# A change to a kernel

A Trainium2 kernel in raw Bass. Each change is traced through the code before it is run; then its result is given, and at the end why.

## The inputs

The reference program's inputs, by name, type and shape:

~~~text
x: float32 [64, 128, 128]
adj: float32 [128, 128]
L0_gnn_W: float32 [128, 128]
L0_gnn_b_lin: float32 [128]
L0_gnn_b: float32 [128]
L0_ffn_Wg: float32 [8, 128]
L0_ffn_bg: float32 [8]
L0_ffn_W1: float32 [8, 512, 128]
L0_ffn_b1: float32 [8, 512]
L0_ffn_W2: float32 [8, 128, 512]
L0_ffn_b2: float32 [8, 128]
L1_gnn_Wg0: float32 [128, 128]
L1_gnn_bg0: float32 [128]
L1_gnn_Wg1: float32 [128, 128]
L1_gnn_bg1: float32 [128]
L1_gnn_Wih: float32 [4, 512, 128]
L1_gnn_Whh: float32 [4, 512, 128]
L1_gnn_bih: float32 [4, 512]
L1_gnn_bhh: float32 [4, 512]
L1_ffn_router_w: float32 [8, 128]
L1_ffn_w1: float32 [8, 128, 128]
L1_ffn_b1: float32 [8, 128]
L1_ffn_w2: float32 [8, 128, 128]
L1_ffn_b2: float32 [8, 128]
L2_gnn_W_lin: float32 [128, 128]
L2_gnn_W_val: float32 [128, 128]
L2_gnn_a: float32 [4, 32]
L2_gnn_W_out: float32 [128, 128]
L2_gnn_src: int32 [256]
L2_gnn_dst: int32 [256]
L2_ffn_gate_w: float32 [128, 16]
L2_ffn_gate_b: float32 [16]
L2_ffn_w1: float32 [16, 128, 256]
L2_ffn_b1: float32 [16, 256]
L2_ffn_w2: float32 [16, 256, 128]
L2_ffn_b2: float32 [16, 128]
L2_ffn_gamma: float32 [128]
L2_ffn_beta: float32 [128]
L3_gnn_W: float32 [3, 128, 128]
L3_gnn_bias: float32 [128]
L3_ffn_gate_w: float32 [128, 8]
L3_ffn_gate_b: float32 [8]
L3_ffn_W1: float32 [8, 128, 256]
L3_ffn_b1: float32 [8, 256]
L3_ffn_W2: float32 [8, 256, 128]
L3_ffn_b2: float32 [8, 128]
~~~

## The kernel

This version passes the check below. Parts that the changes do not touch are left out, as marked.

~~~python
from contextlib import ExitStack
import concourse.bass as bass
from concourse import mybir
P = 128
NB = 64
GB = 4
NG = NB // GB
COLS = GB * P
EPS = 1e-5
HALF = P // 2
ALU = mybir.AluOpType
ACT = mybir.ActivationFunctionType
# ... lines 13 to 20 left out
        self.n, self.odd, self.least = n, odd, least
# ... lines 22 to 33 left out
def over_groups(engine, group, count=NG):
    first, end = group_number(0), group_number(count - 1)
    group(first, None, first.next())
# ... lines 37 to 42 left out
def over_groups_wide(engine, group, count=NG, head=2, tail=2):
# ... lines 44 to 54 left out
def over_groups_ahead(engine, group, reach, count=NG):
# ... lines 56 to 86 left out
    def sem(self, name):
        s = self.ctx.enter_context(self.nc.semaphore(f"{self.tag}_{name}"))
        self.sems.append(s)
        return s
# ... lines 91 to 101 left out
def split_experts(nc, tag, chip, keep, raw_count, K, turned):
# ... lines 103 to 105 left out
    with Phase(nc, tag) as ph:
        turn = [ph.bank(f"turn{i}") for i in range(4)]
# ... lines 108 to 112 left out
        def source(c):
            return turn[c % 4][:, :] if turned else raw[:, c * COLS:(c + 1) * COLS]
        @block.tensor
        def _(pe):
            if turned:
                pe.wait_ge(chip.raw_loaded, raw_count)
                for c in range(CHUNKS):
# ... lines 120 to 122 left out
                    for b in range(GB):
                        mm = pe.transpose(tile_of(turn[c % 4], b), tile_of(raw[:, c * COLS:(c + 1) * COLS], b),
# ... lines 125 to 127 left out
        def _(scalar):
            scalar.wait_ge(chip.raw_loaded, raw_count)
            for c in range(CHUNKS):
                if turned:
                    scalar.wait_ge(w_turned, c + 1)
                scalar.activation(high[:, c * COLS:(c + 1) * COLS], source(c), ACT.Copy).then_inc(w_high, 1)
# ... lines 134 to 142 left out
def mixture(nc, tag, chip, split, tables, E, HT, act, weighting, residual):
    K = E * HT
    NH = 8
    SCALE, HALVES, DOWN = 1, 2, 5
    S_OUT, S_BACK, S_ADD, S_FINISH = DOWN, DOWN + 1, DOWN + 2, DOWN + 4
    if K > 8:
        S_BACK, S_ADD, S_FINISH = DOWN + 2, DOWN + 4, DOWN + 8
    U = K // 8
    if K < 32:
        LEAD = 2
        S_STATS, S_AGGREGATE, S_NORMAL = 0, U, 3 * U + U // 2
        S_TURN, S_TAKE, S_LOW, S_GATE, S_LOGITS, S_TOP, S_EXPERTS = U, 2 * U, 3 * U, 4 * U, 5 * U, 6 * U, 7 * U
        S_ROUTE, S_EXP, S_WEIGHTS, S_TAKE_WEIGHTS = (0, 2 * U, 3 * U, 4 * U, 4 * U + U // 2), U, 7 * U - 1, 8 * U - 1
    else:
        LEAD = 1
        S_STATS, S_AGGREGATE, S_NORMAL = 3, 5, 20
        S_TURN, S_TAKE, S_LOW, S_GATE, S_LOGITS, S_TOP, S_EXPERTS = 0, 1, 2, 4, 6, 7, 8
        S_ROUTE, S_EXP, S_WEIGHTS, S_TAKE_WEIGHTS = (10, 14, 16, 17, 18), 12, 24, 27
    POOLED = (1, 3, 5, 7)
    NS = 4
    THIRDS = 3 * E if 3 * E <= 32 else 96
    full = weighting != "pair"
    A_END = 2 + full
    B_END = A_END + 2
    C_END = B_END + 2
    D_END = C_END + 4 * (weighting == "renormed")
    STEPS = D_END + 7
    b1 = tables["b1"]
    layernorm = residual == "layernorm"
    x = chip.x
    def lows(k, pooled):
        mine = [i for i in range(NH) if (i in POOLED) == pooled]
        return k // NH * len(mine) + sum(i < k % NH for i in mine)
    def is_pooled(k):
        return k % NH in POOLED
    high, low = split
    held = NG if LEAD == 2 else 2
    xt_low_guard = nc.sbuf_tensor(f"{tag}_xt_low", [P, held * COLS], F32R, side="right")
    xt_low = xt_low_guard.__enter__()
    def turned(buf, g):
        return group_of(buf, g) if LEAD == 2 else buf[:, g.odd * COLS:(g.odd + 1) * COLS]
    with Phase(nc, tag) as ph:
        sb, bank, sem = ph.sb, ph.bank, ph.sem
        norm = Norm(ph, chip)
        xn = norm.xn
        xt_high = sb("xt_high", [P, held * COLS], F32R)
        xt = sb("xt", [P, COLS])
        selector = sb("selector", [3 * E, E * P], BF16)
        b2s = [sb(f"b2_{n}", [3 * E, P], BF16) for n in range(3)]
        logits = sb("logits", [P, GB, E])
        top = sb("top", [P, GB, 8])
        top_at = sb("top_at", [P, GB, 8], U32)
        top_atf = sb("top_atf", [P, GB, 2])
        shifted = sb("shifted", [P, GB, 2])
        pair = sb("pair", [P, GB, 2])
        if full:
            all_shifted = sb("all_shifted", [P, GB, E])
            all_exp = sb("all_exp", [P, GB, E])
        total = sb("total", [P, GB])
        inverse = sb("inverse", [P, GB])
        hot = sb("hot", [P, GB, 2, E])
        thirds = sb("thirds", [P, GB, THIRDS], BF16)
        scratches = [sb(f"scratch{i}", [P, 1]) for i in range(4)]
        own_weights = [sb(f"own_weights{i}", [3 * E, COLS], BF16) for i in range(2)]
        hid = [sb(f"hid{i}", [P, COLS]) for i in range(NS)]
        scaled = [sb(f"scaled{i}", [P, COLS]) for i in range(NS)]
        hid_high = [sb(f"hid_high{i}", [P, COLS], F32R) for i in range(NH)]
        hid_low = [sb(f"hid_low{i}", [P, COLS], F32R) for i in range(NH)]
        out_t = sb("out_t", [P, COLS])
        b2_left = out_t[0:3 * E, 0:P]
        if layernorm:
            normed = out_t
            mix_stats = sb("mix_stats", [P, GB, 6])
            mix_moments = sb("mix_moments", [P, GB, 2])
            mix_var = sb("mix_var", [P, GB])
            mix_rstd = sb("mix_rstd", [P, GB])
        up = [bank(f"up{i}") for i in range(UPS)]
        spread = [bank(f"spread{i}") for i in range(2)]
        down = [bank(f"down{i}") for i in range(2)]
        turn = bank("turn")
# ... lines 223 to 228 stand in the diff
        top_ready = sem("top_ready")
        top_at_ready = sem("top_at_ready")
        step = sem("step")
        exp_ready = sem("exp_ready")
        thirds_clear = sem("thirds_clear")
        thirds_turned = sem("thirds_turned")
        weights_ready = sem("weights_ready")
        selector_step = sem("selector_step")
        b2_step = sem("b2_step")
        up_ready = sem("up_ready")
        hid_ready = sem("hid_ready")
        scaled_ready = sem("scaled_ready")
        high_ready = sem("high_ready")
        low_ready = {False: sem("low_ready"), True: sem("low_ready_pool")}
        down_ready = sem("down_ready")
        spread_ready = sem("spread_ready")
        out_ready = sem("out_ready")
        back_ready = sem("back_ready")
        added = sem("added")
        if layernorm:
            mix_step = sem("mix_step")
            mix_rstd_step = sem("mix_rstd_step")
            mix_out = sem("mix_out")
        def wait_low(engine, g, k):
            p = is_pooled(k)
            engine.wait_ge(low_ready[p], g * lows(K, p) + (lows(k, p) + 1))
        def tiles(engine, stages, extra, prepare):
            def group(g, ahead):
                for k in range(K):
                    for stage, lag in stages:
                        if k >= lag:
                            stage(g, k - lag)
                        elif g.least:
                            stage(g.last(), K + k - lag)
                    if g.least:
                        extra(g.last(), k)
                    prepare(ahead, k)
            over_groups_ahead(engine, group, 3)
            end = group_number(NG - 1)
            for k in range(K):
                for stage, lag in stages:
                    if k < lag:
                        stage(end, K + k - lag)
                extra(end, k)
        block = nc.Block()
        block.__enter__()
        @block.tensor
        def _(pe):
            def turn_tokens(h):
# ... lines 278 to 283 stand in the diff
            def gate_products(h, weights_before):
                pe.wait_ge(xt_ready, h + 1)
                if weights_before is not None:
                    pe.wait_ge(weights_ready, weights_before)
                for b in range(GB):
                    mm = pe.matmul(small[:, b * E:(b + 1) * E], tile_of(xt, b), tables["gates"], start=True, stop=True)
                mm.then_inc(gate_ready, 1)
            def turn_weights(h, logits_before):
                pe.wait_ge(step, h * STEPS + STEPS)
                pe.wait_ge(logits_ready, logits_before)
                for b in range(GB):
                    mm = pe.transpose(tile_of(small[0:THIRDS, :].bitcast(BF16), b), thirds[:, b, :], chip.ident_bf[:, :])
                mm.then_inc(thirds_turned, 1)
            def prepare(ahead, k):
                one, lead = ahead(1), ahead(LEAD)
                if lead and k == S_TURN:
                    turn_tokens(lead)
                if lead and k == S_GATE:
                    gate_products(lead, lead - (LEAD - 1))
                if one and k == S_WEIGHTS:
                    turn_weights(one, one + LEAD if lead else NG)
            def first_product(g, k):
                if k >= UPS or g.least:
# ... lines 307 to 318 stand in the diff
                        pe.wait_ge(scaled_ready, (g * E + (e - 1)) * HT)
                    pe.matmul(spread[e % 2][:, :], selector[:, e * P:(e + 1) * P], own_weights[g.odd][:, :],
                              start=True, stop=True).then_inc(spread_ready, 1)
            def second_product(g, k):
                bank = down[g.odd][:, :]
                if k == 0:
                    if g.least >= 2:
                        pe.wait_ge(added, g - 1)
                    for n in range(3):
                        pe.matmul(bank, b2s[n][:, :], own_weights[g.odd][:, :], start=(n == 0), stop=False)
                    if residual != "plain":
                        pe.matmul(bank, chip.ident_r, turned(xt_high, g), start=False, stop=False)
                        pe.matmul(bank, chip.ident_r, turned(xt_low, g), start=False, stop=False)
                wait_low(pe, g, k)
                w = slice((K + k) * P, (K + k + 1) * P)
                n = k % NH
                pe.matmul(bank, high[:, w], hid_high[n][:, :], start=False, stop=False)
                pe.matmul(bank, high[:, w], hid_low[n][:, :], start=False, stop=False)
                pe.matmul(bank, low[:, w], hid_high[n][:, :], start=False, stop=(k == K - 1))\
                    .then_inc(down_ready, 1)
            def turn_back(g, k):
                if k == S_BACK:
                    pe.wait_ge(out_ready, g + 1)
# ... lines 342 to 350 stand in the diff
            if LEAD == 2:
                turn_tokens(second)
# ... lines 353 to 371 stand in the diff
                    scalar.activation(all_exp[:, :, :], all_shifted[:, :, :], ACT.Exp)
                scalar.activation(pair[:, :, :], shifted[:, :, :], ACT.Exp).then_inc(exp_ready, 1)
            def take_weights(h):
                scalar.wait_ge(thirds_turned, h + 1)
                if h.least >= 2:
                    scalar.wait_ge(spread_ready, (h - 1) * E)
                    scalar.wait_ge(down_ready, (h - 2) * K + 1)
                scalar.activation(own_weights[h.odd][:, :], small[0:3 * E, :].bitcast(BF16)[:, 0:COLS], ACT.Copy)\
                    .then_inc(weights_ready, 1)
            def prepare(ahead, k):
                one, lead = ahead(1), ahead(LEAD)
                if one and k == S_EXP:
                    exponentials(one)
                if lead and k == S_TAKE:
                    take_turned(lead)
                if one and k == S_TAKE_WEIGHTS:
                    take_weights(one)
            def high_half(g, k):
                scalar.wait_ge(scaled_ready, g * K + (k + 1))
                if k >= NH or g.least:
                    scalar.wait_ge(down_ready, g * K + (k - NH + 1))
                scalar.activation(hid_high[k % NH][:, :], scaled[k % NS][:, :], ACT.Copy).then_inc(high_ready, 1)
            def activate(g, k):
                scalar.wait_ge(up_ready, g * K + (k + 1))
                if k >= NS or g.least:
                    scalar.wait_ge(scaled_ready, g * K + (k - NS + 1))
                scalar.activation(hid[k % NS][:, :], up[k % UPS][:, :], act, bias=b1[:, k:k + 1])\
                    .then_inc(hid_ready, 1)
            def take_out(g, k):
                if k == S_OUT:
                    scalar.wait_ge(down_ready, g * K + K)
                    if g.least:
                        scalar.wait_ge(back_ready, g.n)
                        if layernorm:
                            scalar.wait_ge(mix_out, g * 3)
                    scalar.activation(out_t[:, :], down[g.odd][:, :], ACT.Copy).then_inc(out_ready, 1)
            first, second = group_number(0), group_number(1)
            take_turned(first)
            if LEAD == 2:
                take_turned(second)
            exponentials(first)
            take_weights(first)
            scalar.wait_ge(b2_step, 6)
            tiles(scalar, ((high_half, HALVES), (activate, 0)), take_out, prepare)
        @block.vector
        def _(dve):
            def split_b2():
                dve.tensor_copy(b2_left, tables["b2"]).then_inc(b2_step, 1)
                dve.wait_ge(b2_step, 1)
                for n in range(3):
                    dve.tensor_copy(b2s[n][:, :], b2_left).then_inc(b2_step, 1)
                    dve.wait_ge(b2_step, 2 * n + 2)
                    if n < 2:
                        dve.tensor_tensor(b2_left, b2_left, b2s[n][:, :], ALU.subtract).then_inc(b2_step, 1)
                        dve.wait_ge(b2_step, 2 * n + 3)
            def normalise(h):
# ... lines 428 to 433 stand in the diff
                    dve.wait_ge(step, (h - 1) * STEPS + A_END)
                dve.tensor_tensor(logits[:, :, :], small[:, 0:GB * E].rearrange("p (b e) -> p b e", b=GB),
                                  tables["gate_bias"].unsqueeze(1).to_broadcast([P, GB, E]), ALU.add)\
                    .then_inc(logits_ready, 1)
            def largest(h):
                wait_apart(dve, logits_ready, h + 1, scratches[0])
                for b in range(GB):
                    op = dve.max(top[:, b, :], logits[:, b, :])
                op.then_inc(top_ready, 1)
            def experts_of(h):
                wait_apart(dve, top_ready, h + 1, scratches[1])
                for b in range(GB):
                    op = dve.max_index(top_at[:, b, :], top[:, b, :], logits[:, b, :])
                op.then_inc(top_at_ready, 1)
            def over_pair(ap):
                return ap.unsqueeze(2).to_broadcast([P, GB, 2])
            def route(h, part):
                at = [{0: 0, 1: A_END, 2: B_END, 3: C_END, 4: D_END}[part]]
                def then(op):
                    op.then_inc(step, 1)
                    at[0] += 1
                def wait_steps():
                    dve.wait_ge(step, h * STEPS + at[0])
                if part == 0:
                    dve.wait_ge(top_at_ready, h + 1)
                    if h.least:
                        dve.wait_ge(step, h * STEPS)
                    then(dve.tensor_copy(top_atf[:, :, :], top_at[:, :, 0:2]))
                    if h.least:
                        dve.wait_ge(exp_ready, h.n)
                    if full:
                        then(dve.tensor_tensor(all_shifted[:, :, :], logits[:, :, :],
                                               top[:, :, 0:1].to_broadcast([P, GB, E]), ALU.subtract))
                    then(dve.tensor_tensor(shifted[:, :, :], top[:, :, 0:2],
                                           top[:, :, 0:1].to_broadcast([P, GB, 2]), ALU.subtract))
                if part == 1:
                    dve.wait_ge(exp_ready, h + 1)
                    then(dve.reduce_sum(total[:, :], (all_exp if full else pair)[:, :, :], AX.X))
                    wait_steps()
                    then(dve.reciprocal(inverse[:, :], total[:, :]))
                if part == 2:
                    wait_steps()
                    then(dve.tensor_tensor(pair[:, :, :], pair[:, :, :], over_pair(inverse[:, :]), ALU.mult))
                    then(dve.tensor_tensor(hot[:, :, :, :],
                                           chip.numbers[:, 0:E].unsqueeze(1).unsqueeze(1).to_broadcast([P, GB, 2, E]),
                                           top_atf[:, :, :].unsqueeze(3).to_broadcast([P, GB, 2, E]), ALU.is_equal))
                if part == 3 and weighting == "renormed":
                    wait_steps()
                    then(dve.reduce_sum(total[:, :], pair[:, :, :], AX.X))
                    wait_steps()
                    then(dve.tensor_scalar(total[:, :], total[:, :], 1e-12, None, ALU.max))
                    wait_steps()
                    then(dve.reciprocal(inverse[:, :], total[:, :]))
                    wait_steps()
                    then(dve.tensor_tensor(pair[:, :, :], pair[:, :, :], over_pair(inverse[:, :]), ALU.mult))
                if part == 4:
                    wait_steps()
                    then(dve.tensor_tensor(hot[:, :, :, :], hot[:, :, :, :],
                                           pair[:, :, :].unsqueeze(3).to_broadcast([P, GB, 2, E]), ALU.mult))
                    wait_steps()
                    left = hot[:, :, 0, :]
                    then(dve.tensor_tensor(left, left, hot[:, :, 1, :], ALU.add))
                    if h.least:
                        dve.wait_ge(thirds_turned, h.n)
                    for n in range(3):
                        third = thirds[:, :, n * E:(n + 1) * E]
                        wait_steps()
                        then(dve.tensor_copy(third, left))
                        if n < 2:
                            wait_steps()
                            then(dve.tensor_tensor(left, left, third, ALU.subtract))
            def prepare(ahead, k):
                one, lead, three = ahead(1), ahead(LEAD), ahead(3)
                if three and k == S_STATS:
                    norm.statistics(dve, three)
                if three and k == S_AGGREGATE:
                    norm.aggregate(dve, three)
                if three and k == S_NORMAL:
                    normalise(three)
# ... lines 513 to 518 stand in the diff
                    largest(lead)
                if lead and k == S_EXPERTS:
                    experts_of(lead)
            def scale(g, k):
                dve.wait_ge(hid_ready, g * K + (k + 1))
                if k % HT == 0:
                    dve.wait_ge(spread_ready, g * E + (k // HT + 1))
                if k >= NS or g.least:
                    wait_low(dve, g, k - NS)
                dve.tensor_tensor(scaled[k % NS][:, :], hid[k % NS][:, :], spread[k // HT % 2][:, :], ALU.mult)\
                    .then_inc(scaled_ready, 1)
            def low_half(g, k):
                if is_pooled(k):
                    return
                dve.wait_ge(high_ready, g * K + (k + 1))
                if k >= NH or g.least:
                    dve.wait_ge(down_ready, g * K + (k - NH + 1))
                dve.tensor_tensor(hid_low[k % NH][:, :], scaled[k % NS][:, :], hid_high[k % NH][:, :].bitcast(F32),
                                  ALU.subtract).then_inc(low_ready[False], 1)
            def add_out(g, k):
                if k == S_ADD and not layernorm:
                    dve.wait_ge(back_ready, g + 1)
                    dve.tensor_tensor(group_of(x, g), group_of(x, g), down[g.odd][:, :], ALU.add).then_inc(added, 1)
                if k == S_ADD and layernorm:
                    if g.least:
                        dve.wait_ge(mix_rstd_step, g * 2)
                    wait_apart(dve, back_ready, g + 1, scratches[2])
                    for b in range(GB):
                        op = dve.bn_stats(mix_stats[:, b, :], tile_of(down[g.odd], b))
                    op.then_inc(mix_step, 1)
                    wait_apart(dve, mix_step, g * 2 + 1, scratches[3])
                    for b in range(GB):
                        op = dve.bn_aggr(mix_moments[:, b, :], mix_stats[:, b, :])
                    op.then_inc(mix_step, 1)
                if k == S_FINISH and layernorm:
                    dve.wait_ge(mix_rstd_step, g * 2 + 2)
                    for b in range(GB):
                        op = dve.tensor_scalar(tile_of(normed, b), tile_of(down[g.odd], b),
                                               mix_moments[:, b, 0:1], mix_rstd[:, b:b + 1], ALU.subtract, ALU.mult)
                    op.then_inc(added, 1)
            first, second, third = (group_number(n) for n in range(3))
            norm.moments(dve, first)
# ... lines 561 to 566 stand in the diff
            largest(first)
            experts_of(first)
            dve.wait_ge(thirds_clear, 1)
            for part in range(5):
# ... lines 571 to 576 stand in the diff
            tiles(dve, ((scale, SCALE), (low_half, HALVES)), add_out, prepare)
        @block.gpsimd
# ... lines 579 to 584 stand in the diff
                if ahead(3) and k == S_AGGREGATE:
                    norm.deviation(pool, ahead(3))
                if ahead(LEAD) and k == S_LOW:
                    low_tokens(ahead(LEAD))
            def low_half(g, k):
                if not is_pooled(k):
                    return
                pool.wait_ge(high_ready, g * K + (k + 1))
                if k >= NH or g.least:
                    pool.wait_ge(down_ready, g * K + (k - NH + 1))
                pool.tensor_tensor(hid_low[k % NH][:, :], scaled[k % NS][:, :], hid_high[k % NH][:, :].bitcast(F32),
                                   ALU.subtract).then_inc(low_ready[True], 1)
            def outer_norm(g, k):
                if not layernorm:
                    return
                wide = by_graph(normed[:, :])
                if k == S_ADD + 1:
                    if g.least:
                        pool.wait_ge(added, g.n)
                    pool.wait_ge(mix_step, g * 2 + 2)
                    pool.tensor_tensor(mix_var[:, :], mix_moments[:, :, 1], chip.eps[:, :], ALU.add)\
                        .then_inc(mix_rstd_step, 1)
                    pool.wait_ge(mix_rstd_step, g * 2 + 1)
                    pool.tensor_tensor(mix_rstd[:, :], mix_var[:, :], chip.minus_half[:, :], ALU.pow)\
                        .then_inc(mix_rstd_step, 1)
                if k == S_FINISH + 1:
                    pool.wait_ge(added, g + 1)
                    pool.tensor_tensor(wide, wide, tables["gamma"].unsqueeze(1).to_broadcast([P, GB, P]),
                                       ALU.mult).then_inc(mix_out, 1)
                if k == S_FINISH + 5:
                    pool.wait_ge(mix_out, g * 3 + 1)
                    pool.tensor_tensor(wide, wide, tables["beta"].unsqueeze(1).to_broadcast([P, GB, P]),
                                       ALU.add).then_inc(mix_out, 1)
                if k == S_FINISH + 9:
                    pool.wait_ge(mix_out, g * 3 + 2)
                    xg = group_of(x, g)
                    pool.tensor_tensor(xg, xg, normed[:, :], ALU.add).then_inc(mix_out, 1)
            first, second, third = (group_number(n) for n in range(3))
            norm.deviation(pool, first)
            norm.deviation(pool, second)
            pool.memset(thirds[:, :, :], 0.0).then_inc(thirds_clear, 1)
            pool.memset(selector[:, :], 0.0).then_inc(selector_step, 1)
            rows = selector[:, :].rearrange("r (e p) -> r e p", p=P)
            for n in range(3):
                pool.wait_ge(selector_step, n + 1)
                pool.affine_select(out=rows, in_=rows, compare_op=ALU.not_equal, fill=1.0, base=-n * E,
                                   pattern=[[-1, E], [0, P]], channel_multiplier=1).then_inc(selector_step, 1)
            low_tokens(first)
            norm.deviation(pool, third)
            if LEAD == 2:
                low_tokens(second)
            tiles(pool, ((low_half, HALVES),), outer_norm, prepare)
        block.__exit__(None, None, None)
    xt_low_guard.__exit__(None, None, None)
class Norm:
    def __init__(self, ph, chip):
        self.x, self.minus_half, self.eps = chip.x, chip.minus_half, chip.eps
        self.scratch = ph.sb("scratch", [P, 1])
        self.stats, self.means, self.var_eps, self.rstd, self.xn = (
            [ph.sb(f"{name}{i}", shape) for i in range(2)] for name, shape in (
                ("stats", [P, GB, 6]), ("means", [P, GB, 2]), ("var_eps", [P, GB]), ("rstd", [P, GB]),
                ("xn", [P, COLS])))
        self.stats_step = ph.sem("stats_step")
        self.rstd_step = ph.sem("rstd_step")
        self.xn_ready = ph.sem("xn_ready")
    def moments(self, dve, h):
        self.statistics(dve, h)
        self.aggregate(dve, h)
    def statistics(self, dve, h):
        if h.least >= 2:
            dve.wait_ge(self.xn_ready, h - 1)
        for b in range(GB):
            op = dve.bn_stats(self.stats[h.odd][:, b, :], graph_of(self.x, h, b))
        op.then_inc(self.stats_step, 1)
    def aggregate(self, dve, h):
        stats, means = self.stats[h.odd], self.means[h.odd]
        wait_apart(dve, self.stats_step, h * 2 + 1, self.scratch)
        for b in range(GB):
            op = dve.bn_aggr(means[:, b, :], stats[:, b, :])
        op.then_inc(self.stats_step, 1)
# ... lines 665 to 681 left out
def attention(nc, chip, ins, load_next):
    with Phase(nc, "att") as ph:
# ... lines 684 to 686 left out
        xt = ph.sb("xt", [P, COLS])
# ... lines 688 to 697 left out
        turn, project, turn_h, scores, turn_p, mix = (ph.bank(n) for n in
                                                      ("turn", "project", "turn_h", "scores", "turn_p", "mix"))
        loaded = ph.sem("loaded")
        turn_ready = ph.sem("turn_ready")
        xt_ready = ph.sem("xt_ready")
# ... lines 703 to 722 left out
        def _(pe):
            def turn_tokens(h):
                pe.wait_ge(norm.xn_ready, h + 1)
                if h.least:
                    pe.wait_ge(xt_ready, h.n)
                for b in range(GB):
                    mm = pe.transpose(tile_of(turn, b), tile_of(xn[h.odd], b), chip.ident)
                mm.then_inc(turn_ready, 1)
            def projection(h):
                pe.wait_ge(xt_ready, h + 1)
                if h.least:
                    pe.wait_ge(ht_ready, h.n)
                pe.matmul(project[:, :], weight[:, :], xt[:, :], start=True, stop=True).then_inc(project_ready, 1)
# ... lines 736 to 780 left out
        def _(scalar):
            def take_turned(h):
                scalar.wait_ge(turn_ready, h + 1)
                if h.least:
                    scalar.wait_ge(project_ready, h.n)
                scalar.activation(xt[:, :], turn[:, :], ACT.Copy).then_inc(xt_ready, 1)
# ... lines 787 to 791 left out
            def take_turned_h(h):
# ... lines 793 to 795 left out
                scalar.activation(hn[h.odd][:, :], turn_h[:, :], ACT.Copy).then_inc(hn_ready, 1)
# ... lines 797 to 805 left out
            def take_probs(g):
# ... lines 807 to 809 left out
                scalar.activation(prob_t[:, :], turn_p[:, :], ACT.Copy).then_inc(prob_t_ready, 1)
            def group(g, ahead):
                one, two = ahead(1), ahead(2)
                exponentials(g)
                if two:
                    take_turned(two)
# ... lines 816 to 820 left out
            for n in range(2):
                take_turned(group_number(n))
# ... lines 823 to 826 left out
        def _(dve):
# ... lines 828 to 857 left out
            def normalise(h):
                if h.least >= 2:
                    dve.wait_ge(turn_ready, h - 1)
# ... lines 861 to 890 left out
def three_hops(nc, chip, ins, load_next):
    with Phase(nc, "hops") as ph:
# ... lines 893 to 946 left out
        def _(scalar):
            def group(g, ahead):
                for b in (0, 2):
                    take(scalar, lambda o, i: scalar.activation(o, i, ACT.Copy), near_ready, g, b)
# ... lines 951 to 1003 left out
def convolutions(nc, chip, ins, hidden, lstm_w, lstm_loaded):
    with Phase(nc, "conv") as ph:
# ... lines 1006 to 1012 left out
        first = ph.sb("first", [P, COLS])
        second = ph.sb("second", [P, COLS])
# ... lines 1015 to 1048 left out
        def _(pe):
# ... lines 1050 to 1061 left out
            def second_projection(g):
# ... lines 1063 to 1065 left out
                for b in range(GB):
                    mm = pe.matmul(tile_of(project1, b), tile_of(first, b), w1[:, :], start=True, stop=True)
                mm.then_inc(project1_ready, 1)
            def second_gathers(g):
# ... lines 1070 to 1072 left out
                for b in range(GB):
                    mm = pe.matmul(tile_of(gather1, b), tile_of(second, b), chip.adj_t[:, :], start=True, stop=True)
# ... lines 1075 to 1091 left out
        def _(scalar):
            def take_near(h):
# ... lines 1094 to 1096 left out
                scalar.activation(near[:, :], gather[:, :], ACT.Copy).then_inc(near_ready, 1)
            def take_first(h):
# ... lines 1099 to 1101 left out
                scalar.activation(first[:, :], first_sum[:, :], ACT.Relu).then_inc(first_ready, 1)
# ... lines 1103 to 1118 left out
        def _(dve):
# ... lines 1120 to 1129 left out
            def add_bias1(g):
# ... lines 1131 to 1133 left out
                dve.tensor_tensor(by_graph(second[:, :]), by_graph(project1[:, :]),
# ... lines 1135 to 1162 left out
def lstms(nc, chip, hidden, lstm_w, lstm_loaded, load_next):
    with Phase(nc, "lstm") as ph:
# ... lines 1165 to 1171 left out
        turned = ph.sem("turned")
        weights_ready = ph.sem("weights_ready")
        gate_ready = ph.sem("gate_ready")
# ... lines 1175 to 1216 left out
        def _(pe):
            pe.wait_ge(lstm_loaded, 32)
            for c in range(8):
                if c >= 8:
                    pe.wait_ge(weights_ready, c - 7)
# ... lines 1222 to 1224 left out
                mm.then_inc(turned, 1)
            pe.wait_ge(weights_ready, 8)
            def unit(p, graphs, pair, s, c, units, later, gates_before, opening):
# ... lines 1228 to 1232 left out
                for j in gates_of(s):
                    mm = pe.matmul(as_windows(gates[c][j], p, graphs), weight[:, ((p - 1) * 4 + j) * P:((p - 1) * 4 + j + 1) * P],
                                   windows(p, graphs, pair, c, s), start=True, stop=(s == 0))
                    if s == 0:
                        mm.then_inc(gate_ready, 1)
                if s:
                    pe.wait_ge(state_ready, units - 1)
                    for j in gates_of(s):
                        at = (16 + (p - 1) * 4 + j) * P
                        pe.matmul(columns(gates[c][j], p, graphs), weight[:, at:at + P], columns(state[c], p, graphs),
                                  start=False, stop=True).then_inc(gate_ready, 1)
# ... lines 1244 to 1251 left out
        def _(scalar):
            for c in range(8):
                scalar.wait_ge(turned, c + 1)
                scalar.activation(weight[:, c * COLS:(c + 1) * COLS], gates[c // 4][c % 4][:, :], ACT.Copy)\
                    .then_inc(weights_ready, 1)
            def unit(p, graphs, pair, s, c, units, later, gates_before, opening):
                if not (p == 1 and opening):
                    scalar.wait_ge(state_ready, units - 1)
                for n, j in enumerate(gates_of(s)):
                    scalar.wait_ge(gate_ready, gates_before + (n + 1))
# ... lines 1262 to 1295 left out
def add_hidden(nc, chip, hidden):
    with Phase(nc, "fold") as ph:
        copy = [ph.sb(f"copy{i}", [P, COLS]) for i in range(2)]
        turn = [ph.bank(f"turn{i}") for i in range(2)]
        copy_ready = ph.sem("copy_ready")
        turn_ready = ph.sem("turn_ready")
# ... lines 1302 to 1305 left out
        def _(scalar):
            def group(g, behind, ahead):
                if g.least >= 2:
                    scalar.wait_ge(turn_ready, g - 1)
                scalar.activation(copy[g.odd][:, :], group_of(hidden, g), ACT.Copy).then_inc(copy_ready, 1)
            over_groups_wide(scalar, group)
        @block.tensor
        def _(pe):
            def group(g, behind, ahead):
# ... lines 1315 to 1317 left out
                for b in range(GB):
                    mm = pe.transpose(tile_of(turn[g.odd], b), tile_of(copy[g.odd], b), chip.ident)
                mm.then_inc(turn_ready, 1)
            over_groups_wide(pe, group)
        @block.vector
        def _(dve):
            def group(g, behind, ahead):
                dve.wait_ge(turn_ready, g + 1)
                dve.tensor_tensor(group_of(chip.x, g), group_of(chip.x, g), turn[g.odd][:, :], ALU.add)\
# ... lines 1327 to 1488 left out
def edge_scores(nc, chip, t, load_next):
    with Phase(nc, "esco") as ph:
        norm = Norm(ph, chip)
        xn = norm.xn
        xt = ph.sb("xt", [P, COLS])
# ... lines 1494 to 1496 left out
        turn, queries, values, score = (ph.bank(n) for n in ("turn", "queries", "values", "score"))
        sums = [ph.bank(f"sums{i}") for i in range(2)]
        turn_ready = ph.sem("turn_ready")
        xt_ready = ph.sem("xt_ready")
# ... lines 1501 to 1523 left out
        def _(pe):
            def turn_tokens(h):
                pe.wait_ge(norm.xn_ready, h + 1)
                if h.least:
                    pe.wait_ge(xt_ready, h.n)
                for b in range(GB):
                    mm = pe.transpose(tile_of(turn, b), tile_of(xn[h.odd], b), chip.ident)
                mm.then_inc(turn_ready, 1)
            def project(h):
                pe.wait_ge(xt_ready, h + 1)
                if h.least:
                    pe.wait_ge(query_taken, h.n)
                for b in range(GB):
                    mm = pe.matmul(tile_of(queries, b), tile_of(xt, b), t.weights[:, 0:P], start=True, stop=True)
# ... lines 1538 to 1540 left out
                for b in range(GB):
                    mm = pe.matmul(tile_of(values, b), tile_of(xt, b), t.weights[:, P:2 * P], start=True, stop=True)
# ... lines 1543 to 1579 left out
        def _(scalar):
            def take_turned(h):
                scalar.wait_ge(turn_ready, h + 1)
                if h.least:
                    scalar.wait_ge(value_ready, h.n)
                scalar.activation(xt[:, :], turn[:, :], ACT.Copy).then_inc(xt_ready, 1)
            def take_query(h):
# ... lines 1587 to 1589 left out
                scalar.activation(query[:, :], queries[:, :], ACT.Copy).then_inc(query_taken, 1)
            def small(h):
                for i in range(2):
# ... lines 1593 to 1595 left out
                    scalar.activation(small_sum[i][:, :], sums[i][:, :], ACT.Copy, scale=LRELU).then_inc(small_ready, 1)
            def group(g, ahead):
                one, two = ahead(1), ahead(2)
                if two:
                    take_turned(two)
# ... lines 1601 to 1604 left out
            take_turned(group_number(0))
            take_query(group_number(0))
            take_turned(group_number(1))
# ... lines 1608 to 1611 left out
        def _(dve):
            def normalise(h):
                if h.least >= 2:
                    dve.wait_ge(turn_ready, h - 1)
# ... lines 1616 to 1652 left out
def edge_softmax(nc, chip, t):
    with Phase(nc, "esof") as ph:
# ... lines 1655 to 1662 left out
        turned, back, of_node, of_edge, sum_node, sum_edge = (ph.bank(n) for n in (
            "turned", "back", "of_node", "of_edge", "sum_node", "sum_edge"))
# ... lines 1665 to 1670 left out
        def _(pe):
            for r in range(2):
                for e in range(ET):
                    mm = pe.transpose(turned[:, r * EDGES + e * P:r * EDGES + (e + 1) * P],
# ... lines 1675 to 1702 left out
        def _(dve):
# ... lines 1704 to 1706 left out
            dve.tensor_copy(rows[:, :, :], tiles(turned)).then_inc(step, 1)
# ... lines 1708 to 1728 left out
def edge_sums(nc, chip, t):
    with Phase(nc, "esum") as ph:
# ... lines 1731 to 1775 left out
        def _(scalar):
            def group(g, ahead):
# ... lines 1778 to 1780 left out
                scalar.activation(summed[:, :], sums[:, :], ACT.Copy).then_inc(summed_ready, 1)
# ... lines 1782 to 1807 left out
def setup(nc, chip, ins, keep, x_from):
# ... lines 1809 to 1849 left out
    with Phase(nc, "setup") as ph:
# ... lines 1851 to 1854 left out
        turned, gates_turned, adj_turned = ph.bank("turned"), ph.bank("gates_turned"), ph.bank("adj_turned")
# ... lines 1856 to 1904 left out
        def _(pe):
# ... lines 1906 to 1908 left out
            pe.transpose(turned[:, 0:n_rows], rows[:, :], chip.ident[0:n_rows, 0:n_rows]).then_inc(turn_done, 1)
# ... lines 1910 to 1915 left out
        def _(dve):
            dve.wait_ge(turn_done, 5)
            dve.tensor_copy(chip.columns[:, :], turned[:, 0:n_rows]).then_inc(columns_ready, 1)
# ... lines 1919 to 1935 left out
def load_experts(engine, chip, w1, w2, turned):
    tiles = w1.shape[0] * w1.shape[2] // P if not turned else w1.shape[0] * w1.shape[1] // P
    first = chip.raw[:, 0:tiles * P].rearrange("p (e f) -> p e f", e=w1.shape[0])
    second = chip.raw[:, tiles * P:2 * tiles * P]
    if turned:
        first = chip.raw[:, 0:tiles * P].rearrange("p (r f) -> p r f", f=P)
        engine.dma_start(first, w1.rearrange("e (t h) d -> h (e t) d", h=P)).then_inc(chip.raw_loaded, 16)
        second = second.rearrange("p (e f) -> p e f", e=w2.shape[0])
        engine.dma_start(second, w2.rearrange("e d h -> d e h")).then_inc(chip.raw_loaded, 16)
    else:
        engine.dma_start(first, w1.rearrange("e d h -> d e h")).then_inc(chip.raw_loaded, 16)
        second = second.rearrange("p (r f) -> p r f", f=P)
        engine.dma_start(second, w2.rearrange("e (t h) d -> h (e t) d", h=P)).then_inc(chip.raw_loaded, 16)
EXPERTS = {"L0": ("L0_ffn_W1", "L0_ffn_W2", 8, 4, ACT.Relu, "pair", "plain", True),
# ... lines 1950 to 1952 left out
def program(nc, ins, out, layers=("G0", "L0", "G1", "L1", "G2", "L2", "G3", "L3")):
    with ExitStack() as keep:
# ... lines 1955 to 1962 left out
        for name in ("0", "1", "2", "3"):
            w1, w2, E, HT, act, weighting, residual, turned = EXPERTS["L" + name]
            raw = nc.sbuf_tensor(f"raw_experts{name}", [P, 2 * E * HT * P], F32, side="right")
            chip.raw = raw.__enter__()
            def load(engine, w1=w1, w2=w2, turned=turned):
                load_experts(engine, chip, ins[w1], ins[w2], turned)
# ... lines 1969 to 1977 left out
            if "L" + name in layers:
                with ExitStack() as halves:
                    split = split_experts(nc, "split" + name, chip, halves, count, E * HT, turned)
# ... lines 1981 to 2016 left out
~~~

## The check

Each version is built for the chip and then run in the instruction-level simulator with its race detector on. The run must end, and the outputs must be finite and agree with the reference within bounds. A version can fail by a data race, a semaphore race, a deadlock, NaN or inf, wrong values, a read of memory that it has not written, or a refusal by the build. The simulator fills memory that was never written with NaN and refuses most reads of bytes that still belong to an earlier tile.

## Change 1, to the kernel above

~~~diff
--- before.py
+++ after.py
@@ -223,6 +223,7 @@
         small = bank("small")
         turn_ready = sem("turn_ready")
         xt_ready = sem("xt_ready")
+        xt_high_ready = sem("xt_high_ready")
         xt_low_ready = sem("xt_low_ready")
         gate_ready = sem("gate_ready")
         logits_ready = sem("logits_ready")
@@ -278,6 +279,7 @@
                 pe.wait_ge(norm.xn_ready, h + 1)
                 if h.least:
                     pe.wait_ge(xt_ready, h.n)
+                    pe.wait_ge(xt_high_ready, h.n)
                 for b in range(GB):
                     mm = pe.transpose(tile_of(turn, b), tile_of(xn[h.odd], b), chip.ident)
                 mm.then_inc(turn_ready, 1)
@@ -307,12 +309,13 @@
                     pe.wait_ge(hid_ready, g * K + (k - UPS + 1))
                 if k == 0:
                     pe.wait_ge(xt_low_ready, g + 1)
-                    pe.wait_ge(weights_ready, g + 1)
                 w = slice(k * P, (k + 1) * P)
                 bank = up[k % UPS][:, :]
                 pe.matmul(bank, high[:, w], turned(xt_high, g), start=True, stop=False)
                 pe.matmul(bank, high[:, w], turned(xt_low, g), start=False, stop=False)
                 pe.matmul(bank, low[:, w], turned(xt_high, g), start=False, stop=True).then_inc(up_ready, 1)
+                if k == 0:
+                    pe.wait_ge(weights_ready, g + 1)
                 if k % HT == 0:
                     e = k // HT
                     if e >= 2 or g.least:
@@ -342,9 +345,6 @@
                     for b in range(GB):
                         mm = pe.transpose(tile_of(down[g.odd], b), tile_of(out_t, b), chip.ident)
                     mm.then_inc(back_ready, 1)
-            pe.wait_ge(selector_step, 4)
-            pe.wait_ge(b2_step, 6)
-            pe.wait_ge(thirds_clear, 1)
             first, second = group_number(0), group_number(1)
             turn_tokens(first)
             gate_products(first, None)
@@ -353,19 +353,18 @@
             turn_weights(first, 1)
             if LEAD == 2:
                 gate_products(second, 1)
+            pe.wait_ge(selector_step, 4)
+            pe.wait_ge(b2_step, 6)
             tiles(pe, ((first_product, 0), (second_product, DOWN)), turn_back, prepare)
         @block.scalar
         def _(scalar):
             def take_turned(h):
                 scalar.wait_ge(turn_ready, h + 1)
-                if h.least:
-                    scalar.wait_ge(gate_ready, h.n)
-                    scalar.wait_ge(xt_low_ready, h.n)
                 if h.least >= 2 and LEAD == 1:
                     scalar.wait_ge(up_ready, (h - 1) * K)
                     scalar.wait_ge(down_ready, (h - 2) * K + 1)
-                scalar.activation(xt[:, :], turn[:, :], ACT.Copy)
-                scalar.activation(turned(xt_high, h), turn[:, :], ACT.Copy).then_inc(xt_ready, 1)
+                    scalar.wait_ge(xt_low_ready, h - 1)
+                scalar.activation(turned(xt_high, h), turn[:, :], ACT.Copy).then_inc(xt_high_ready, 1)
             def exponentials(h):
                 scalar.wait_ge(step, h * STEPS + A_END)
                 if full:
@@ -428,6 +427,12 @@
                 if h.least >= 2:
                     dve.wait_ge(turn_ready, h - 1)
                 norm.normalise(dve, h)
+            def take_plain(h):
+                dve.wait_ge(turn_ready, h + 1)
+                if h.least:
+                    dve.wait_ge(gate_ready, h.n)
+                    dve.wait_ge(xt_low_ready, h.n)
+                dve.tensor_copy(xt[:, :], turn[:, :]).then_inc(xt_ready, 1)
             def take_logits(h):
                 dve.wait_ge(gate_ready, h + 1)
                 if h.least:
@@ -513,6 +518,8 @@
                 for part in range(5):
                     if one and k == S_ROUTE[part]:
                         route(one, part)
+                if lead and k == S_TAKE:
+                    take_plain(lead)
                 if lead and k == S_LOGITS:
                     take_logits(lead)
                 if lead and k == S_TOP:
@@ -561,6 +568,7 @@
             norm.moments(dve, second)
             normalise(first)
             normalise(second)
+            take_plain(first)
             split_b2()
             norm.moments(dve, third)
             take_logits(first)
@@ -571,6 +579,7 @@
                 route(first, part)
             normalise(third)
             if LEAD == 2:
+                take_plain(second)
                 take_logits(second)
                 largest(second)
                 experts_of(second)
@@ -579,6 +588,7 @@
         def _(pool):
             def low_tokens(h):
                 pool.wait_ge(xt_ready, h + 1)
+                pool.wait_ge(xt_high_ready, h + 1)
                 pool.tensor_tensor(turned(xt_low, h), xt[:, :], turned(xt_high, h).bitcast(F32),
                                    ALU.subtract).then_inc(xt_low_ready, 1)
             def prepare(ahead, k):
~~~

### Trace

1. The hunks, in order.
- Hunk 1 adds the semaphore `xt_high_ready`.
- Hunk 2: PE `turn_tokens` also waits on `xt_high_ready` before rewriting PSUM bank `turn`.
- Hunk 3: the `weights_ready` wait in `first_product` moves below the three `up` matmuls; touches `own_weights`, `spread`.
- Hunks 4 and 5: PE's waits on `selector_step` and `b2_step` move to just before `tiles`; its `thirds_clear` wait goes.
- Hunk 5, scalar part: `take_turned` loses the `xt` copy and the waits on `gate_ready` and `xt_low_ready` at `h.n`, gains `xt_low_ready` at `h - 1` for LEAD 1, and increments `xt_high_ready`.
- Hunk 6: new DVE `take_plain` copies `turn` to `xt`, increments `xt_ready`.
- Hunks 7 to 9: `take_plain` is called at `S_TAKE` and in the prologue.
- Hunk 10: pool `low_tokens` also waits on `xt_high_ready`.

2. Constants. L0 has E = 8, HT = 4, so K = 32, LEAD = 1, `held` = 2, S_TURN = 0, S_TAKE = 1, S_LOW = 2, S_GATE = 4. The other layers' entries are left out; the K < 32 branch (LEAD = 2) is traced with U as a symbol. `turn` is one bank, [128, 512] fp32, all four quadrants.

3. Operands of `take_plain`. `dve.tensor_copy(xt[:, :], turn[:, :])` has one PSUM input and an fp32 SBUF output; VectorE may read PSUM. PE writes `turn` in `turn_tokens(h)` before `turn_ready` reaches h + 1. The instruction is legal and reads written bytes. No buffer is added.

4. Is `turn` rewritten under a reader? `turn_tokens(h)` waits `xt_ready >= h.n` and `xt_high_ready >= h.n`. For h = 1 both are 1, for h = 8 both 8, for h = 15 both 15: the DVE copy and the scalar copy of group h - 1 have completed. Each semaphore has one incrementing engine, once per group. PE against the readers is closed by those two waits.

5. Are the two readers of `turn` ordered against each other? Before the change ScalarE made both copies. Now:
- scalar: `scalar.wait_ge(turn_ready, h + 1)`, then `scalar.activation(turned(xt_high, h), turn[:, :], ACT.Copy)`.
- DVE: `dve.wait_ge(turn_ready, h + 1)`, then `dve.tensor_copy(xt[:, :], turn[:, :])`.

At h = 0, `h.least` is 0, so each has only `turn_ready >= 1`. On ScalarE `take_turned(first)` is the first instruction of the block. On DVE it follows `norm.moments` and `normalise` of groups 0 and 1, where `h.least >= 2` is false; nothing printed there waits on ScalarE. The bodies of `norm.normalise` and `norm.deviation` are left out. No DVE line waits on `xt_high_ready`, and no scalar line now waits on `xt_ready`.

At h = 8 with LEAD = 1, DVE adds `gate_ready >= 8` and `xt_low_ready >= 8`, which imply the scalar copy of group 7 only. ScalarE adds `up_ready >= 224`, `down_ready >= 193`, `xt_low_ready >= 7`, all from earlier groups. Both copies sit at k = 1 of group 7. Before its copy DVE runs `scale(7, 0)`, waiting for `activate(7, 0)`, which ScalarE issues at k = 0, ahead of `take_turned`. Before its copy ScalarE runs `high_half(6, 31)`, waiting for `scale(6, 31)`, issued at DVE's k = 0, ahead of `take_plain`. No chain links the two copies; h = 15 is the same.

The Trainium skill, "PSUM — Partial Sum Buffer", states that two engines on one bank and quadrant at once raise `PSUM_COLLISION`, a ScalarE read against a VectorE read included, and that colliding readers mostly get wrong data. Both copies cover the whole bank and are released by one increment. This is an unordered bank conflict in every group, first at group 0.

6. The single buffer `xt`. Its readers are `gate_products` and `low_tokens`. The waits that left ScalarE reappear on the new writer: `dve.wait_ge(gate_ready, h.n)` and `dve.wait_ge(xt_low_ready, h.n)`. For h = 1 they demand gate 0 and low 0. Readers wait `xt_ready >= h + 1`, now raised by the DVE copy itself. Both directions hold.

7. `xt_high` and `xt_low`. With LEAD = 1, h = 2 reuses slot 0. ScalarE waits `up_ready >= 32` (all first products of group 0), `down_ready >= 1` (the residual matmuls of group 0 precede that increment, and that page states that matmuls complete in program order) and `xt_low_ready >= 1` (pool's read of slot 0). h = 1 takes the fresh slot 1. The pool write of `xt_low` slot 0 at h = 2 follows `xt_high_ready >= 3`, hence those same PE reads. PE's `xt_low_ready >= g + 1` implies `xt_high_ready >= g + 1` through the pool. With LEAD = 2 every group owns a slot, so no reuse arises.

8. The moved `weights_ready` wait. The `up` matmuls read `high`, `low`, `xt_high`, `xt_low`, never `own_weights`. The wait still precedes the `spread` matmul at k = 0, and `second_product(g, 0)` comes at k = 5. Both readers stay behind it.

9. The moved and removed PE waits. `selector` is read in `first_product`, `b2s` in `second_product`, both inside `tiles`, below the waits. `thirds` is read in `turn_weights(first, 1)` after `step >= STEPS`; DVE executes `dve.wait_ge(thirds_clear, 1)` before `route(first, part)` raises `step`. The memset is ordered through DVE.

10. A cycle in the prologue? PE turns group 0 after `xn_ready >= 1`; DVE copies; PE gates; DVE takes logits and routes, with `exponentials(first)` on ScalarE. With LEAD = 2, ScalarE first needs `turn_ready >= 2`; `turn_tokens(second)` needs `xn_ready >= 2`, `xt_ready >= 1`, `xt_high_ready >= 1`, all raised before `route`. `take_plain(second)` needs `gate_ready >= 1` and `xt_low_ready >= 1`; `low_tokens(first)` precedes `norm.deviation(pool, third)`. `gate_products(second, 1)` then finds `xt_ready = 2`. Every wait is met.

11. A cycle in the loop? LEAD = 1: DVE at k = 1 of group g needs `turn_ready >= g + 2` from PE's k = 0. PE there needs `weights_ready >= g + 1` (k = 27 of group g - 1), the low half of tile 27 (k = 29 of g - 1) and the copies of group g, all earlier. LEAD = 2: DVE at 2U needs PE's turn at U, and gate and low of group g + 1 from the previous group; PE's gate at 4U needs DVE's 2U. Dependencies point backwards only.

12. Weighing. Steps 4 and 6 to 11 close on quoted waits; values, counts and progress hold. Step 5 stays open: `take_plain` and `take_turned` read bank `turn` with no semaphore between them, on every schedule, from the first group of the first mixture layer. The doubt is whether the race detector counts read against read on a bank; the Trainium skill does not say. Since the hardware rule names that pair, the forecast is a PSUM bank conflict reported as a data race.

Verdict before the run: it fails with a data race (chance of passing: 20 in 100).

### Result

The version failed with a data race.

~~~text
PsumBankConflict: PSUM bank conflict (core 0): Activation READ(mix0_turn) and the earlier DVE READ(mix0_turn) both use PSUM bank 6, partitions 0-31, and nothing orders them: the earlier instruction is DVE instruction #401 and engine Activation is only synchronized with DVE instructions through #396.
Prior Instruction I-5877 : DVE TensorCopy wait:S[mix0_turn_ready]>=1 out=[dt.float32@mix0_xt_set:[[512, 128], [1, 512]]] in=[dt.float32@mix0_turn_set:[[512, 128], [1, 512]]]  update:S[mix0_xt_ready]++1
Current Instruction I-4016 : ACT Activation wait:S[mix0_turn_ready]>=1 out=[dt.float32r@mix0_xt_high_set:[[1024, 128], [1, 512]]] in=[dt.float32@mix0_turn_set:[[512, 128], [1, 512]], 0, 1, 0] func=ActivationFunctionType.Copy  update:S[mix0_xt_high_ready]++1
~~~

## Trying a fix

Step 5 found this fault. Activation I-4016 and the earlier DVE TensorCopy I-5877, DVE instruction #401, both wait only for `mix0_turn_ready` >= 1 and read `mix0_turn`, bank 6. Activation knows DVE through #396. A repair needs one reader to await the other's completion in every group.

~~~diff
--- before.py
+++ after.py
@@ -430,4 +430,5 @@
             def take_plain(h):
                 dve.wait_ge(turn_ready, h + 1)
+                dve.wait_ge(xt_high_ready, h + 1)
                 if h.least:
                     dve.wait_ge(gate_ready, h.n)
~~~

The added wait puts every DVE read of `turn` after the ScalarE read of the same group. The next PE write waits for both copies. The new risk is a cycle, but before `take_turned` ScalarE needs only DVE work issued ahead of `take_plain`, in the prologue and for both LEAD values. Each semaphore keeps one incrementing engine and its count. A second race hidden by the first, or an order in left-out code, remains the smaller doubt. Chance of passing: 87 in 100.

The patched version passed the check.

The pass confirms that `xt_high_ready >= h + 1` orders the two readings and brings no deadlock, though not on a chip, where the patched version was not run. The patch cures the fault: the overlap of the two copies, which it takes away, is one that one bank does not allow. DVE now also waits for whatever `take_turned` waits for on ScalarE. "In every group" is too wide: with LEAD 2, group 1 is already ordered through `exp_ready`. Nor must a reader wait: one engine could read the bank alone.

## Why change 1 failed

The rule comes from the Trainium skill, "PSUM — Partial Sum Buffer": two engines may not touch one bank and quadrant at once, reads against reads included. In the passing kernel ScalarE made both copies out of `turn`, so the bank had one reading engine and its queue kept the copies apart.

A chip would be harmed whenever the two copies overlap: by that page it raises `PSUM_COLLISION` and the readers mostly get wrong data.

The trace in hindsight. Step 5 decided it. Its words "in every group" reach too far where LEAD is 2: ScalarE there runs `take_turned(second)` before `exponentials(first)`, and DVE waits for `exp_ready >= 1` in `route(first, part)` before `take_plain(second)`, so the two reads of group 1 are ordered. The result settles the doubt of step 12: the race detector does report a read against a read on one bank. The row of 1024 elements of `mix0_xt_high` confirms `held` = 2 from step 2. Step 5 rested in part on the left-out bodies of `norm.normalise` and `norm.deviation` and said so; the message shows that they do not order the two copies of group 0. The conflict in later groups was not reached. The values and progress claimed in steps 6 to 11 were borne out only in the patched version, with its one further wait.

To carry over. When a copy out of PSUM moves to another engine, list every engine that still reads that bank and, for readers on different engines that touch the same quadrant, look for an order between the reads themselves, by one semaphore or by a chain of waits. A shared wait on the producer releases both and orders neither against the other.
